# A change to a kernel

A Trainium2 kernel in raw Bass for eight cores. Each change is traced through the code before it is run; then its result is given, and at the end why.

## The inputs

From the reference program:

~~~python
kernel_name = 'mk_conv_preact_d1_conv_nchw128_79d41f'
_drawn_inputs = setup_inputs
def setup_inputs(seed: int = 0):
    np.random.seed(seed)
    _w = jnp.asarray
    def _rec_inputs():
        import jax
        import jax.numpy as jnp
        _gk = jax.random.key(seed)
        x = -8.268e-05 + 0.9999 * jax.random.normal(jax.random.fold_in(_gk, 1), (8, 128, 224, 224), jnp.float32)
        return x
    x = _rec_inputs()
    def _L0_conv_setup():
        import jax, jax.numpy as jnp
        import numpy as np
        WS = 7
        NUM_HEADS = 4
        key = jax.random.key(seed)
        k1, k2, k3 = jax.random.split(key, 3)
        B, C, H, W = (8, 128, 224, 224)
        x = jax.random.normal(k1, (B, C, H, W), dtype=jnp.float32)
        w_qkv = jax.random.normal(k2, (3 * C, C), dtype=jnp.float32) * C ** (-0.5)
        w_proj = jax.random.normal(k3, (C, C), dtype=jnp.float32) * C ** (-0.5)
        return {'x': x, 'w_qkv': w_qkv, 'w_proj': w_proj}
    _L0_conv_all = _L0_conv_setup()
    _L0_conv_in = {k: v for k, v in _L0_conv_all.items() if k in ('w_qkv', 'w_proj', )}
    del _L0_conv_all
    return {
        "x": x,
        "L0_conv_w_qkv": _L0_conv_in["w_qkv"],
        "L0_conv_w_proj": _L0_conv_in["w_proj"],
    }
def setup_inputs(seed=0):
    import zlib
    import numpy as np
    out = dict(_drawn_inputs(seed))
    spreads = {}
    factors = {}
    for name, (base, spread) in spreads.items():
        noise = np.random.default_rng([zlib.crc32(name.encode()), seed]).standard_normal(out[name].shape)
        drawn = base * np.exp(spread * noise) if base else spread * noise
        out[name] = jnp.asarray(drawn.astype(out[name].dtype))
    for name, factor in factors.items():
        out[name] = (out[name] * factor).astype(out[name].dtype)
    return out
~~~

## The kernel

This version passes the check below.

~~~python
import concourse.bass as bass
from concourse import mybir
from contextlib import ExitStack
FP32 = mybir.dt.float32
FP32R = mybir.dt.float32r
ALU = mybir.AluOpType
ACT = mybir.ActivationFunctionType
AX = mybir.AxisListType
WS = 7
N = WS * WS
NH = 4
GROUPS = 32
EPS = 1e-5
def window_attention_groupnorm_kernel(nc, x, w_qkv_t, w_proj_t, group_mean, out):
    P, PIXELS = x.shape
    C = P
    HD = C // NH
    SCALE = HD ** -0.5
    OCT = 8
    TOK = OCT * N
    UNIT = 2 * OCT
    UTOK = UNIT * N
    NUNIT = PIXELS // UTOK
    PAIRS = UNIT // 2
    PN = PAIRS * N
    HALF = P // 2
    UPS = 2
    STRIP = UPS * UTOK
    STRIPS = PIXELS // STRIP
    SLOTS = STRIPS // 2
    PIECES = STRIP // TOK
    COUNTS = PIXELS // TOK
    SLACK = HALF - N + 1
    BANK = 512
    RING = 2
    EXPS = 4
    assert NUNIT * UTOK == PIXELS and STRIPS * STRIP == PIXELS and STRIPS == 2 * SLOTS
    EARLY = 20
    EARLY_SHARE, LATE_SHARE = EARLY / STRIPS, (STRIPS - EARLY) / STRIPS
    WARM_COUNT, WARM_MEAN, WARM_COEF = 8, 1, 2
    LATE_STEPS = 4
    BETWEEN, VAR, DEV, GROUP_STEPS = 2, 3, 4, 6
    COEF_STEPS = 2
    PADS = 14
    LEAD = 2
    TAIL = NUNIT - 4
    LEAD_P = (LEAD + 2, LEAD + 5)
    VALUES_FROM, ATTEND_FROM = 1, 2
    ctx = ExitStack()
    with ctx:
        def sb(name, shape, dtype=FP32):
            return ctx.enter_context(nc.sbuf_tensor(name, shape, dtype))
        def pb(name, shape):
            return ctx.enter_context(nc.psum_tensor(name, shape, FP32))
        def sem(name):
            return ctx.enter_context(nc.semaphore(name))
        w_qkv = sb("w_qkv", [P, 3 * C])
        w_proj = sb("w_proj", [P, C])
        w_high = sb("w_high", [P, 2, C], FP32R)
        w_low = sb("w_low", [P, 2, C], FP32R)
        bias = sb("bias", [P, 2])
        group = sb("group", [P, P])
        bn = sb("bn", [P, COUNTS, 6])
        mv_early = sb("mv_early", [P, 2])
        mv_share = sb("mv_share", [P, 2])
        mv_late = sb("mv_late", [P, 2])
        mv = sb("mv", [P, 2])
        apart = sb("apart", [P, 1])
        between = sb("between", [P, 1])
        var = sb("var", [P, 1])
        minus_mean = sb("minus_mean", [P, 1])
        dev = sb("dev", [P, 1])
        spread = sb("spread", [P, 1])
        gvar = sb("gvar", [P, 1])
        minus_half = sb("minus_half", [P, 1])
        coef = sb("coef", [P, 2])
        pixels = sb("pixels", [P, SLOTS, STRIP])
        xn = sb("xn", [P, 2, UNIT, HALF])
        xn_high = sb("xn_high", [P, 2, UTOK], FP32R)
        xn_low = sb("xn_low", [P, 2, UTOK], FP32R)
        keys = sb("keys", [P, 2, UTOK + SLACK])
        queries = sb("queries", [P, 2, UTOK])
        values = sb("values", [P, RING, PAIRS, C])
        expd = sb("expd", [P, EXPS, NH, PN])
        att = sb("att", [P, RING, NH, PN])
        smax = sb("smax", [P, PN])
        half = sb("half", [P, 2, PN])
        den = sb("den", [P, 2, PN])
        rden = sb("rden", [P, 2, PN])
        att_out = sb("att_out", [P, 2, PAIRS, 2, N])
        ps_s = pb("ps_scores", [P, NH, BANK])
        ps_o = pb("ps_out", [P, 2, BANK])
        ps_even = pb("ps_even", [P, BANK])
        ps_odd = pb("ps_odd", [P, BANK])
        GCOL = BANK - 1
        s_w = sem("weights_loaded")
        s_pad = sem("pads_set")
        s_x = [sem(f"strip_loaded{i}") for i in range(SLOTS)]
        s_piece = [sem(f"last_counted_octet_loaded{i}") for i in range(PIECES)]
        s_st = [sem(f"strip_stored{i}") for i in range(SLOTS)]
        s_bn = sem("strip_counted")
        s_early = sem("early_stats_steps_done")
        s_gm = sem("group_mean_in_psum")
        s_c = sem("group_steps_done")
        s_gv = sem("group_var_in_psum")
        s_cp = sem("coef_steps_done")
        s_wh = sem("weights_high_ready")
        s_bias_ps = sem("bias_in_psum")
        s_bias = sem("bias_copied")
        s_last = sem("odd_late_attention_ready")
        s_tail = sem("late_octet_residual_added")
        s_xh = sem("unit_high_ready")
        s_k_ps = sem("octet_k_in_psum")
        s_q_ps = sem("octet_q_in_psum")
        s_v_ps = sem("octet_v_in_psum")
        s_s = sem("scores_in_psum")
        s_max = sem("max_ready")
        s_sub = sem("max_subtracted")
        s_e = sem("exp_ready")
        s_half = sem("half_sums_ready")
        s_den = sem("denominator_ready")
        s_r = sem("reciprocal_ready")
        s_o_ps = sem("attended_in_psum")
        s_p = [sem(f"octet{o}_projected") for o in range(2)]
        s_low = sem("unit_low_ready")
        s_xn = sem("unit_normalised")
        s_k_copied = [sem(f"octet{o}_k_copied") for o in range(2)]
        s_q_copied = [sem(f"octet{o}_q_copied") for o in range(2)]
        s_v_copied = [sem(f"octet{o}_v_copied") for o in range(2)]
        s_free = sem("scores_used")
        s_att = sem("attention_ready")
        s_o = sem("attended_copied")
        s_res = sem("octet_residual_added")
        s_warm = sem("strips_counted_so_far")
        s_mean = sem("channel_mean_ready")
        s_spread = sem("spread_ready")
        s_shift = sem("shift_ready")
        s_wl = sem("weights_low_ready")
        def need(eng, semaphore, value):
            if value > 0:
                eng.wait_ge(semaphore, value)
        def plain(ap):
            return ap.bitcast(FP32)
        def octet_pixels(g):
            return pixels[:, g // PIECES % SLOTS, g % PIECES * TOK:(g % PIECES + 1) * TOK]
        def unit_pixels(u):
            return pixels[:, u // UPS % SLOTS, u % UPS * UTOK:(u % UPS + 1) * UTOK]
        def by_window(ap):
            return ap.rearrange("p (w n) -> p w n", n=N)
        def unit_tokens(u):
            return xn[:, u % 2, :, 0:N]
        counted = list(range(SLOTS, STRIPS)) + list(range(SLOTS))
        def loads_before(s):
            return (2 if s < SLOTS else 3) - (s % SLOTS == counted[-1])
        def attended_banks(u):
            return ps_o if u < TAIL else ps_s[:, 2:4, :] if u % 2 else ps_s[:, 0:2, :]
        def projected_banks(u):
            return ps_s[:, 0:2, :] if u >= TAIL and u % 2 == 0 else ps_o
        def steps(stages, end=NUNIT):
            offsets = [offset for _, offset in stages]
            for t in range(-max(offsets), end):
                for stage, offset in stages:
                    if 0 <= t + offset < NUNIT:
                        stage(t + offset)
        block = ctx.enter_context(nc.Block())
        @block.sync
        def _(sp):
            def load(s):
                sp.dma_start(pixels[:, s % SLOTS, :],
                             x[:, s * STRIP:(s + 1) * STRIP]).then_inc(s_x[s % SLOTS], 16)
            for n, s in enumerate(counted[:-1]):
                need(sp, s_bn, n - SLOTS + 1)
                load(s)
                if n == 1:
                    sp.dma_start(w_qkv[:, :], w_qkv_t).then_inc(s_w, 16)
                    sp.dma_start(w_proj[:, :], w_proj_t).then_inc(s_w, 16)
                    sp.dma_start(group[:, :], group_mean).then_inc(s_w, 16)
            sp.wait_ge(s_bn, SLOTS)
            for o in range(PIECES):
                g = counted[-1] * PIECES + o
                sp.dma_start(octet_pixels(g), x[:, g * TOK:(g + 1) * TOK]).then_inc(s_piece[o], 16)
            sp.wait_ge(s_bn, STRIPS - 4).then_inc(s_warm, 1)
            sp.wait_ge(s_bn, STRIPS).then_inc(s_warm, 1)
            for s in range(STRIPS - UPS):
                if (s + 1) * UPS < TAIL:
                    sp.wait_ge(s_o_ps, LEAD + (s + 1) * UPS + 1)
                else:
                    sp.wait_ge(s_tail, 2)
                sp.dma_start(out[:, s * STRIP:(s + 1) * STRIP],
                             pixels[:, s % SLOTS, :]).then_inc(s_st[s % SLOTS], 16)
                if 0 < s <= SLOTS:
                    sp.wait_ge(s_st[s - 1], 16)
                    load(s - 1 + SLOTS)
            for u in range(TAIL, NUNIT):
                for o in range(2):
                    sp.wait_ge(s_tail, 2 * (u - TAIL + 1) + o + 1)
                    sp.dma_start(out[:, (2 * u + o) * TOK:(2 * u + o + 1) * TOK],
                                 octet_pixels(2 * u + o)).then_inc(s_st[u // UPS % SLOTS], 16)
            for slot in range(SLOTS):
                sp.wait_ge(s_st[slot], 16 * (1 + (2 * UPS if slot >= TAIL // UPS % SLOTS else 1)))
        @block.gpsimd
        def _(pool):
            pool.memset(xn[:, :, :, :], 0.0).then_inc(s_pad, 1)
            pool.memset(plain(xn_high[:, :, :]), 0.0).then_inc(s_pad, 1)
            pool.memset(plain(xn_low[:, :, :]), 0.0).then_inc(s_pad, 1)
            pool.memset(keys[:, :, :], 0.0).then_inc(s_pad, 1)
            pool.memset(queries[:, :, :], 0.0).then_inc(s_pad, 1)
            pool.memset(values[:, :, :, :], 0.0).then_inc(s_pad, 1)
            pool.memset(att[:, :, :, :], 0.0).then_inc(s_pad, 1)
            pool.memset(att_out[:, :, :, :, :], 0.0).then_inc(s_pad, 1)
            pool.memset(plain(w_high[:, :, :]), 0.0).then_inc(s_pad, 1)
            pool.memset(plain(w_low[:, :, :]), 0.0).then_inc(s_pad, 1)
            pool.memset(mv[:, :], 0.0).then_inc(s_pad, 1)
            pool.memset(spread[:, :], 0.0).then_inc(s_pad, 1)
            pool.memset(coef[:, :], 0.0).then_inc(s_pad, 1)
            pool.memset(minus_half[:, :], -0.5).then_inc(s_pad, 1)
            pool.wait_ge(s_pad, PADS)
            def low_part(u):
                pool.wait_ge(s_xh, u + 1)
                pool.tensor_tensor(xn_low[:, u % RING, :], unit_pixels(u), plain(xn_high[:, u % RING, :]),
                                   ALU.subtract).then_inc(s_low, 1)
            for u in range(RING):
                low_part(u)
            pool.wait_ge(s_bias_ps, 1)
            pool.wait_ge(s_c, GROUP_STEPS)
            pool.tensor_tensor(coef[:, 0:1], gvar[:, :], minus_half[:, :], ALU.pow).then_inc(s_cp, 1)
            pool.wait_ge(s_cp, 1)
            pool.tensor_tensor(coef[:, 1:2], minus_mean[:, :], coef[:, 0:1],
                               ALU.mult).then_inc(s_cp, 1)
            pool.wait_ge(s_cp, COEF_STEPS).then_inc(s_shift, 1)
            def sum_halves(u):
                a = expd[:, u % EXPS, :, :]
                pool.wait_ge(s_e, u + 1)
                need(pool, s_den, u)
                pool.tensor_tensor(half[:, :, :], a[:, 0:2, :], a[:, 2:4, :],
                                   ALU.add).then_inc(s_half, 1)
            def sum_heads(u):
                pool.wait_ge(s_half, u + 1)
                need(pool, s_r, u - 1)
                pool.tensor_tensor(den[:, u % 2, :], half[:, 0, :], half[:, 1, :],
                                   ALU.add).then_inc(s_den, 1)
            def normalise_attention(u):
                pool.wait_ge(s_r, u + 1)
                pool.wait_ge(s_o_ps, LEAD + u - RING + 1)
                pool.tensor_tensor(att[:, u % RING, :, :], expd[:, u % EXPS, :, :],
                                   rden[:, u % 2, :].unsqueeze(1).broadcast_to([P, NH, PN]),
                                   ALU.mult).then_inc(s_last if u == TAIL + 1 else s_att, 1)
            def next_low_part(u):
                if u >= RING:
                    low_part(u)
            steps([(sum_halves, -2), (sum_heads, -2), (next_low_part, 1), (normalise_attention, -3)])
            normalise_attention(NUNIT - 3)
            sum_halves(NUNIT - 2)
            sum_heads(NUNIT - 2)
            sum_halves(NUNIT - 1)
            sum_heads(NUNIT - 1)
            normalise_attention(NUNIT - 2)
        @block.scalar
        def _(act):
            def loaded(u):
                s = u // UPS
                act.wait_ge(s_x[s % SLOTS], 16 * loads_before(s))
            def high_part(u):
                loaded(u)
                act.wait_ge(s_k_ps, 2 * (LEAD + u - RING + 1))
                act.activation(xn_high[:, u % RING, :], unit_pixels(u), ACT.Copy).then_inc(s_xh, 1)
            for u in range(RING):
                high_part(u)
            act.wait_ge(s_w, 48)
            act.wait_ge(s_cp, 1)
            act.activation(w_high[:, :, :].rearrange("p a c -> p (a c)"), w_qkv[:, 0:2 * C],
                           ACT.Copy, scale=coef[:, 0:1]).then_inc(s_wh, 1)
            act.wait_ge(s_cp, COEF_STEPS)
            act.wait_ge(s_bias, 1)
            def next_high_part(u):
                if u >= RING:
                    high_part(u)
            def normalise(u):
                loaded(u)
                act.wait_ge(s_v_ps, 2 * (LEAD + u - RING + 1))
                act.activation(unit_tokens(u), by_window(unit_pixels(u)), ACT.Identity,
                               scale=coef[:, 0:1], bias=coef[:, 1:2]).then_inc(s_xn, 1)
            def copy_q(u, o, ps, copied):
                act.wait_ge(s_q_ps, 2 * (LEAD + u) + o + 1)
                act.wait_ge(s_s, LEAD + u - RING + 1)
                act.activation(queries[:, u % RING, o * TOK:(o + 1) * TOK], ps[:, 0:TOK],
                               ACT.Identity, bias=bias[:, 0:1]).then_inc(copied, 1)
            def copy_k(u, o, ps, copied):
                act.wait_ge(s_k_ps, 2 * (LEAD + u) + o + 1)
                act.wait_ge(s_s, LEAD + u - RING + 1)
                act.activation(keys[:, u % RING, o * TOK:(o + 1) * TOK], ps[:, 0:TOK],
                               ACT.Identity, bias=bias[:, 1:2]).then_inc(copied, 1)
            def copy_v(u, o, ps, copied):
                act.wait_ge(s_v_ps, 2 * (LEAD + u) + o + 1)
                act.wait_ge(s_o_ps, LEAD + u - RING + 1)
                act.activation(values[:, u % RING, o * PAIRS // 2:(o + 1) * PAIRS // 2, :],
                               ps[:, :].rearrange("p (a c) -> p a c", c=C),
                               ACT.Copy).then_inc(copied, 1)
            def copy_first_k(u):
                copy_k(u, 0, ps_even, s_k_copied[0])
            def copy_first_q(u):
                copy_q(u, 0, ps_odd, s_q_copied[0])
            def copy_second_q(u):
                copy_q(u, 1, ps_even, s_q_copied[1])
            def copy_first_v(u):
                copy_v(u, 0, ps_even, s_v_copied[0])
            def copy_second_v(u):
                copy_v(u, 1, ps_odd, s_v_copied[1])
            def copy_second_k(u):
                copy_k(u, 1, ps_odd, s_k_copied[1])
            def exp(u):
                a = expd[:, u % EXPS, :, :]
                act.wait_ge(s_sub, u + 1)
                act.activation(a, a, ACT.Exp, scale=-SCALE).then_inc(s_e, 1)
            def copy_attended(u):
                act.wait_ge(s_o_ps, LEAD + u + 1)
                act.wait_ge(s_p[1], LEAD_P[1] + u - 1)
                act.activation(att_out[:, u % 2, :, :, :].rearrange("p a j n -> p j a n"),
                               attended_banks(u)[:, :, 0:PN].rearrange("p j (a n) -> p j a n", n=N),
                               ACT.Copy).then_inc(s_o, 1)
            steps([(copy_first_k, 0), (copy_first_q, 0), (copy_second_q, 0), (copy_second_k, 0),
                   (normalise, -2), (next_high_part, 2), (copy_attended, -4), (exp, -1),
                   (copy_first_v, -2), (copy_second_v, -2)], NUNIT - 1)
            copy_first_k(NUNIT - 1)
            copy_first_q(NUNIT - 1)
            copy_second_q(NUNIT - 1)
            copy_second_k(NUNIT - 1)
            normalise(NUNIT - 3)
            copy_attended(NUNIT - 5)
            exp(NUNIT - 2)
            copy_first_v(NUNIT - 3)
            normalise(NUNIT - 2)
            copy_second_v(NUNIT - 3)
            exp(NUNIT - 1)
            copy_attended(NUNIT - 4)
            normalise(NUNIT - 1)
            copy_first_v(NUNIT - 2)
            copy_second_v(NUNIT - 2)
            copy_attended(NUNIT - 3)
            copy_first_v(NUNIT - 1)
            copy_second_v(NUNIT - 1)
            copy_attended(NUNIT - 2)
            copy_attended(NUNIT - 1)
        @block.tensor
        def _(pe):
            def keep_warm(matmuls):
                for _ in range(matmuls):
                    pe.matmul(ps_odd[:, 0:TOK], queries[:, 0, 0:C], queries[:, 0, 0:TOK],
                              start=True, stop=True)
            def normalisation():
                pe.wait_ge(s_warm, 1).then_inc(s_warm, -1)
                keep_warm(WARM_COUNT)
                pe.wait_ge(s_warm, 1).then_inc(s_warm, -1)
                keep_warm(WARM_MEAN)
                pe.wait_ge(s_mean, 1).then_inc(s_mean, -1)
                pe.matmul(ps_s[:, 0, GCOL:GCOL + 1], group[:, :], mv[:, 0:1], start=True,
                          stop=True).then_inc(s_gm, 1)
                pe.wait_ge(s_spread, 1).then_inc(s_spread, -1)
                pe.matmul(ps_s[:, 0, GCOL:GCOL + 1], group[:, :], spread[:, :], start=True,
                          stop=True).then_inc(s_gv, 1)
                keep_warm(WARM_COEF)
                pe.wait_ge(s_shift, 1).then_inc(s_shift, -1)
                for w in range(2):
                    mm = pe.matmul(ps_s[:, 1, GCOL - w:GCOL - w + 1], w_qkv[:, w * C:(w + 1) * C],
                                   coef[:, 1:2], start=True, stop=True)
                mm.then_inc(s_bias_ps, 1)
                pe.wait_ge(s_wl, 1).then_inc(s_wl, -1)
            def three_passes(ps, w, u, o):
                high = xn_high[:, u % RING, o * TOK:(o + 1) * TOK]
                low = xn_low[:, u % RING, o * TOK:(o + 1) * TOK]
                pe.matmul(ps[:, 0:TOK], w_high[:, w, :], high, start=True, stop=False)
                pe.matmul(ps[:, 0:TOK], w_high[:, w, :], low, start=False, stop=False)
                return pe.matmul(ps[:, 0:TOK], w_low[:, w, :], high, start=False, stop=True)
            def project_v(u, o, ps):
                for a in range(PAIRS // 2):
                    w = o * OCT + 2 * a
                    mm = pe.matmul(ps[:, a * C:(a + 1) * C],
                                   xn[:, u % 2, w:w + 2, :].rearrange("p j n -> p (j n)"),
                                   w_qkv[:, 2 * C:3 * C], start=True, stop=True)
                return mm
            def first_k(u):
                pe.wait_ge(s_low, 1).then_inc(s_low, -1)
                pe.wait_ge(s_v_copied[0], 1).then_inc(s_v_copied[0], -1)
                three_passes(ps_even, 1, u, 0).then_inc(s_k_ps, 1)
            def first_q(u):
                pe.wait_ge(s_v_copied[1], 1).then_inc(s_v_copied[1], -1)
                three_passes(ps_odd, 0, u, 0).then_inc(s_q_ps, 1)
            def second_q(u):
                pe.wait_ge(s_k_copied[0], 1).then_inc(s_k_copied[0], -1)
                three_passes(ps_even, 0, u, 1).then_inc(s_q_ps, 1)
            def second_k(u):
                pe.wait_ge(s_q_copied[0], 1).then_inc(s_q_copied[0], -1)
                three_passes(ps_odd, 1, u, 1).then_inc(s_k_ps, 1)
            def first_v(u):
                pe.wait_ge(s_xn, 1).then_inc(s_xn, -1)
                project_v(u, 0, ps_even).then_inc(s_v_ps, 1)
            def second_v(u):
                project_v(u, 1, ps_odd).then_inc(s_v_ps, 1)
            def copied(semaphore):
                pe.wait_ge(semaphore, 1).then_inc(semaphore, -1)
            def scores(u):
                pe.wait_ge(s_q_copied[1], 1).then_inc(s_q_copied[1], -1)
                pe.wait_ge(s_k_copied[1], 1).then_inc(s_k_copied[1], -1)
                pe.wait_ge(s_free, 1).then_inc(s_free, -1)
                for a in range(PAIRS):
                    for j in range(2):
                        t = (2 * a + j) * N
                        for h in range(NH):
                            rows = slice(h * HD, (h + 1) * HD)
                            mm = pe.matmul(ps_s[j * HALF:(j + 1) * HALF, h, a * N:(a + 1) * N],
                                           keys[rows, u % RING, t:t + HALF],
                                           queries[rows, u % RING, t:t + N], start=True, stop=True)
                mm.then_inc(s_s, 1)
            def attend_in(u, banks):
                for a in range(PAIRS):
                    for j in range(2):
                        rows = slice(j * HALF, j * HALF + N)
                        for h in range(NH):
                            mm = pe.matmul(banks[h * HD:(h + 1) * HD, j, a * N:(a + 1) * N],
                                           values[rows, u % RING, a, h * HD:(h + 1) * HD],
                                           att[rows, u % RING, h, a * N:(a + 1) * N],
                                           start=True, stop=True)
                mm.then_inc(s_o_ps, 1)
            def attend(u):
                pe.wait_ge(s_att, 1).then_inc(s_att, -1)
                pe.wait_ge(s_res, 2).then_inc(s_res, -2)
                attend_in(u, ps_o)
            def project(u, o, banks=ps_o):
                tokens = att_out[:, u % RING, :, :, :].rearrange("p a j n -> p (a j n)")
                pe.matmul(banks[:, o, 0:TOK], w_proj[:, :], tokens[:, o * TOK:(o + 1) * TOK],
                          start=True, stop=True).then_inc(s_p[o], 1)
            def project_first(u):
                pe.wait_ge(s_o, 1).then_inc(s_o, -1)
                project(u, 0)
            def project_second(u):
                project(u, 1)
            def step(turn, t):
                first_k(t)
                first_q(t)
                project_second(t - 5)
                second_q(t)
                second_k(t)
                with pe.If(turn >= ATTEND_FROM):
                    attend(t - 4)
                scores(t)
                with pe.If(turn >= VALUES_FROM):
                    first_v(t - 2)
                    second_v(t - 2)
                    project_first(t - 4)
            pe.wait_ge(s_w, 48)
            pe.wait_ge(s_pad, PADS)
            def given(semaphore, count):
                pe.wait_ge(s_pad, PADS).then_inc(semaphore, count)
            given(s_low, LEAD)
            given(s_xn, LEAD)
            given(s_k_copied[0], LEAD)
            given(s_q_copied[0], LEAD)
            given(s_q_copied[1], LEAD)
            given(s_k_copied[1], LEAD)
            given(s_v_copied[0], LEAD + 3)
            given(s_v_copied[1], LEAD + 3)
            given(s_free, LEAD + 1)
            given(s_att, LEAD)
            given(s_res, 2 * (LEAD + 1))
            given(s_o, LEAD_P[0])
            given(s_warm, 2)
            given(s_mean, 1)
            given(s_spread, 1)
            given(s_shift, 1)
            given(s_wl, 1)
            with pe.Fori(0, 2) as round_:
                normalisation()
                first = ATTEND_FROM - ATTEND_FROM * round_
                with pe.Fori(first, round_ * (NUNIT // 2 - ATTEND_FROM - 1) + ATTEND_FROM + 1) as turn:
                    step(turn, 0)
                    step(turn, 1)
            def project_late(u):
                pe.wait_ge(s_o, 1).then_inc(s_o, -1)
                project(u, 0, projected_banks(u))
                project(u, 1, projected_banks(u))
            project_second(TAIL - 1)
            with pe.Fori(0, 2) as late:
                pe.wait_ge(s_att, 1).then_inc(s_att, -1)
                pe.wait_ge(s_free, 1).then_inc(s_free, -1)
                attend_in(TAIL, attended_banks(TAIL))
                with pe.If(late < 1):
                    copied(s_v_copied[0])
                    first_v(NUNIT - 2)
                    copied(s_v_copied[1])
                    second_v(NUNIT - 2)
                pe.wait_ge(s_last, 1).then_inc(s_last, -1)
                attend_in(TAIL + 1, attended_banks(TAIL + 1))
                project_late(TAIL)
                with pe.If(late < 1):
                    copied(s_v_copied[0])
                    first_v(NUNIT - 1)
                    copied(s_v_copied[1])
                    second_v(NUNIT - 1)
                pe.wait_ge(s_res, 2).then_inc(s_res, -2)
                project_late(TAIL + 1)
                with pe.If(late < 1):
                    copied(s_v_copied[0])
                    copied(s_v_copied[1])
        @block.vector
        def _(dve):
            def aggregate(to, first, last):
                return dve.bn_aggr(
                    to, bn[:, first * PIECES:last * PIECES, :].rearrange("p a t -> p (a t)"))
            for n, s in enumerate(counted):
                if n < STRIPS - 1:
                    dve.wait_ge(s_x[s % SLOTS], 16 * (n // SLOTS + 1))
                for o in range(PIECES):
                    if n == STRIPS - 1:
                        dve.wait_ge(s_piece[o], 16)
                    ins = dve.bn_stats(bn[:, n * PIECES + o, :], octet_pixels(s * PIECES + o))
                ins.then_inc(s_bn, 1)
                if n == EARLY:
                    dve.wait_ge(s_bn, EARLY)
                    aggregate(mv_early[:, :], 0, EARLY).then_inc(s_early, 1)
                    dve.wait_ge(s_early, 1)
                    dve.tensor_scalar(mv_share[:, :], mv_early[:, :], EARLY_SHARE, None,
                                      ALU.mult).then_inc(s_early, 1)
            dve.wait_ge(s_bn, STRIPS)
            aggregate(mv_late[:, :], EARLY, STRIPS).then_inc(s_early, 1)
            dve.wait_ge(s_pad, PADS)
            dve.wait_ge(s_early, 3)
            dve.wait_ge(s_gm, 1)
            dve.scalar_tensor_tensor(mv[:, 0:1], mv_late[:, 0:1], LATE_SHARE, mv_share[:, 0:1], ALU.mult,
                                     ALU.add).then_inc(s_mean, 1)
            dve.tensor_tensor(apart[:, :], mv_early[:, 0:1], mv_late[:, 0:1],
                              ALU.subtract).then_inc(s_early, 1)
            dve.scalar_tensor_tensor(mv[:, 1:2], mv_late[:, 1:2], LATE_SHARE, mv_share[:, 1:2], ALU.mult,
                                     ALU.add).then_inc(s_c, 1)
            dve.wait_ge(s_early, LATE_STEPS)
            dve.scalar_tensor_tensor(between[:, :], apart[:, :], EARLY_SHARE * LATE_SHARE, apart[:, :],
                                     ALU.mult, ALU.mult).then_inc(s_c, 1)
            dve.wait_ge(s_c, BETWEEN)
            dve.tensor_tensor(var[:, :], between[:, :], mv[:, 1:2], ALU.add).then_inc(s_c, 1)
            dve.wait_ge(s_gm, 2)
            dve.wait_ge(s_c, VAR)
            dve.tensor_tensor(dev[:, :], mv[:, 0:1], ps_s[:, 0, GCOL:GCOL + 1],
                              ALU.subtract).then_inc(s_c, 1)
            dve.wait_ge(s_c, DEV)
            dve.wait_ge(s_gv, 1)
            dve.scalar_tensor_tensor(spread[:, :], dev[:, :], dev[:, :], var[:, :], ALU.mult,
                                     ALU.add).then_inc(s_spread, 1)
            dve.tensor_tensor(minus_mean[:, :], dev[:, :], mv[:, 0:1], ALU.subtract).then_inc(s_c, 1)
            dve.wait_ge(s_gv, 2)
            dve.tensor_scalar(gvar[:, :], ps_s[:, 0, GCOL:GCOL + 1], EPS, None, ALU.add).then_inc(s_c, 1)
            dve.wait_ge(s_wh, 1)
            dve.scalar_tensor_tensor(w_low[:, :, :].rearrange("p a c -> p (a c)"), w_qkv[:, 0:2 * C],
                                     coef[:, 0:1], plain(w_high[:, :, :]).rearrange("p a c -> p (a c)"),
                                     ALU.mult, ALU.subtract).then_inc(s_wl, 1)
            dve.wait_ge(s_bias_ps, 2)
            dve.tensor_scalar(bias[:, 0:1], ps_s[:, 1, GCOL:GCOL + 1], 1.0, None, ALU.mult)
            dve.tensor_scalar(bias[:, 1:2], ps_s[:, 1, GCOL - 1:GCOL], 1.0, None,
                              ALU.mult).then_inc(s_bias, 1)
            def max_of_heads(u):
                dve.wait_ge(s_s, LEAD + u + 1)
                need(dve, s_sub, u)
                dve.tensor_reduce(smax[:, :], ps_s[:, :, 0:PN].rearrange("p h n -> p n h"), AX.X,
                                  ALU.max).then_inc(s_max, 1)
            def subtract_max(u):
                dve.wait_ge(s_max, u + 1)
                need(dve, s_den, u - EXPS + 3)
                dve.tensor_tensor(expd[:, u % EXPS, :, :],
                                  smax[:, :].unsqueeze(1).broadcast_to([P, NH, PN]),
                                  ps_s[:, :, 0:PN], ALU.subtract).then_inc(s_sub, 1)
                dve.wait_ge(s_sub, u + 1).then_inc(s_free, 1)
            def reciprocal(u):
                dve.wait_ge(s_den, u + 1)
                dve.reciprocal(rden[:, u % 2, :], den[:, u % 2, :]).then_inc(s_r, 1)
            def add_residual(u, o):
                dve.wait_ge(s_p[o], LEAD_P[o] + u + 1)
                px = unit_pixels(u)[:, o * TOK:(o + 1) * TOK]
                add = dve.tensor_tensor(px, projected_banks(u)[:, o, 0:TOK], px, ALU.add)
                add.then_inc(s_res if u < TAIL - 1 else s_tail, 1)
            def add_first_residual(u):
                add_residual(u, 0)
            def add_second_residual(u):
                add_residual(u, 1)
            def normalise_last(u):
                dve.wait_ge(s_r, u + 1)
                dve.wait_ge(s_e, u + 1)
                dve.wait_ge(s_o_ps, LEAD + u - RING + 1)
                dve.tensor_tensor(att[:, u % RING, :, :], expd[:, u % EXPS, :, :],
                                  rden[:, u % 2, :].unsqueeze(1).broadcast_to([P, NH, PN]),
                                  ALU.mult).then_inc(s_last, 1)
            steps([(add_first_residual, -5), (add_second_residual, -5), (reciprocal, -2),
                   (max_of_heads, 0), (subtract_max, 0)])
            add_first_residual(TAIL - 1)
            add_second_residual(TAIL - 1)
            dve.wait_ge(s_tail, 2).then_inc(s_res, 2)
            reciprocal(NUNIT - 2)
            reciprocal(NUNIT - 1)
            add_first_residual(TAIL)
            add_second_residual(TAIL)
            dve.wait_ge(s_tail, 4).then_inc(s_free, 1)
            normalise_last(NUNIT - 1)
            add_first_residual(TAIL + 1)
            add_second_residual(TAIL + 1)
            dve.wait_ge(s_tail, 6).then_inc(s_res, 2)
            for u in range(TAIL + 2, NUNIT):
                add_first_residual(u)
                add_second_residual(u)
def kernel(x, L0_conv_w_qkv, L0_conv_w_proj):
    import numpy as np
    import concourse.bacc as bacc
    from concourse.bass_utils import run_bass_kernel_spmd
    x = np.asarray(x)
    B, C, H, W = x.shape
    windows = x.reshape(B, C, H // WS, WS, W // WS, WS).transpose(0, 1, 2, 4, 3, 5)
    windows = np.ascontiguousarray(windows).reshape(B, C, H * W)
    size = C // GROUPS
    shared = {
        "w_qkv_t": np.ascontiguousarray(np.asarray(L0_conv_w_qkv).T),
        "w_proj_t": np.ascontiguousarray(np.asarray(L0_conv_w_proj).T),
        "group_mean": np.kron(np.eye(GROUPS, dtype=np.float32),
                              np.full((size, size), 1.0 / size, np.float32)),
    }
    maps = [{"x": windows[b], **shared} for b in range(B)]
    nc = bacc.Bacc("TRN2", target_bir_lowering=False, num_devices=B)
    args = [nc.dram_tensor(n, a.shape, FP32, kind="ExternalInput").ap() for n, a in maps[0].items()]
    out = nc.dram_tensor("out", windows.shape[1:], FP32, kind="ExternalOutput").ap()
    window_attention_groupnorm_kernel(nc, *args, out)
    r = run_bass_kernel_spmd(nc, maps, core_ids=list(range(B)))
    y = np.stack([r.results[b]["out"] for b in range(B)])
    y = y.reshape(B, C, H // WS, W // WS, WS, WS).transpose(0, 1, 2, 4, 3, 5)
    return np.ascontiguousarray(y).reshape(B, C, H, W)
~~~

## The check

Each version is built for the chip and then run in the instruction-level simulator with its race detector on. The run must end, and the outputs must be finite and agree with the reference within bounds. A version can fail by a data race, a semaphore race, a deadlock, NaN or inf, wrong values, a read of memory that it has not written, or a refusal by the build. The simulator fills memory that was never written with NaN and refuses most reads of bytes that still belong to an earlier tile.

## Change 1, to the kernel above

~~~diff
--- before.py
+++ after.py
@@ -35,13 +35,13 @@
     RING = 2
     EXPS = 4
     assert NUNIT * UTOK == PIXELS and STRIPS * STRIP == PIXELS and STRIPS == 2 * SLOTS
-    EARLY = 20
+    EARLY = 26
     EARLY_SHARE, LATE_SHARE = EARLY / STRIPS, (STRIPS - EARLY) / STRIPS
     WARM_COUNT, WARM_MEAN, WARM_COEF = 8, 1, 2
     LATE_STEPS = 4
     BETWEEN, VAR, DEV, GROUP_STEPS = 2, 3, 4, 6
     COEF_STEPS = 2
-    PADS = 14
+    PADS = 15
     LEAD = 2
     TAIL = NUNIT - 4
     LEAD_P = (LEAD + 2, LEAD + 5)
@@ -56,6 +56,8 @@
             return ctx.enter_context(nc.semaphore(name))
         w_qkv = sb("w_qkv", [P, 3 * C])
         w_proj = sb("w_proj", [P, C])
+        w_proj_high = sb("w_proj_high", [P, C], FP32R)
+        w_proj_low = sb("w_proj_low", [P, C], FP32R)
         w_high = sb("w_high", [P, 2, C], FP32R)
         w_low = sb("w_low", [P, 2, C], FP32R)
         bias = sb("bias", [P, 2])
@@ -87,7 +89,8 @@
         half = sb("half", [P, 2, PN])
         den = sb("den", [P, 2, PN])
         rden = sb("rden", [P, 2, PN])
-        att_out = sb("att_out", [P, 2, PAIRS, 2, N])
+        att_high = sb("att_out_high", [P, 2, PAIRS, 2, N], FP32R)
+        att_low = sb("att_out_low", [P, 2, PAIRS, 2, N], FP32R)
         ps_s = pb("ps_scores", [P, NH, BANK])
         ps_o = pb("ps_out", [P, 2, BANK])
         ps_even = pb("ps_even", [P, BANK])
@@ -107,6 +110,9 @@
         s_wh = sem("weights_high_ready")
         s_bias_ps = sem("bias_in_psum")
         s_bias = sem("bias_copied")
+        s_ph = sem("output_weights_high_ready")
+        s_pl = sem("output_weights_low_ready")
+        s_oh = sem("attended_high_ready")
         s_last = sem("odd_late_attention_ready")
         s_tail = sem("late_octet_residual_added")
         s_xh = sem("unit_high_ready")
@@ -207,7 +213,8 @@
             pool.memset(queries[:, :, :], 0.0).then_inc(s_pad, 1)
             pool.memset(values[:, :, :, :], 0.0).then_inc(s_pad, 1)
             pool.memset(att[:, :, :, :], 0.0).then_inc(s_pad, 1)
-            pool.memset(att_out[:, :, :, :, :], 0.0).then_inc(s_pad, 1)
+            pool.memset(plain(att_high[:, :, :, :, :]), 0.0).then_inc(s_pad, 1)
+            pool.memset(plain(att_low[:, :, :, :, :]), 0.0).then_inc(s_pad, 1)
             pool.memset(plain(w_high[:, :, :]), 0.0).then_inc(s_pad, 1)
             pool.memset(plain(w_low[:, :, :]), 0.0).then_inc(s_pad, 1)
             pool.memset(mv[:, :], 0.0).then_inc(s_pad, 1)
@@ -215,6 +222,9 @@
             pool.memset(coef[:, :], 0.0).then_inc(s_pad, 1)
             pool.memset(minus_half[:, :], -0.5).then_inc(s_pad, 1)
             pool.wait_ge(s_pad, PADS)
+            pool.wait_ge(s_ph, 1)
+            pool.tensor_tensor(w_proj_low[:, :], w_proj[:, :], plain(w_proj_high[:, :]),
+                               ALU.subtract).then_inc(s_pl, 1)
             def low_part(u):
                 pool.wait_ge(s_xh, u + 1)
                 pool.tensor_tensor(xn_low[:, u % RING, :], unit_pixels(u), plain(xn_high[:, u % RING, :]),
@@ -264,9 +274,10 @@
                 loaded(u)
                 act.wait_ge(s_k_ps, 2 * (LEAD + u - RING + 1))
                 act.activation(xn_high[:, u % RING, :], unit_pixels(u), ACT.Copy).then_inc(s_xh, 1)
+            act.wait_ge(s_w, 48)
+            act.activation(w_proj_high[:, :], w_proj[:, :], ACT.Copy).then_inc(s_ph, 1)
             for u in range(RING):
                 high_part(u)
-            act.wait_ge(s_w, 48)
             act.wait_ge(s_cp, 1)
             act.activation(w_high[:, :, :].rearrange("p a c -> p (a c)"), w_qkv[:, 0:2 * C],
                            ACT.Copy, scale=coef[:, 0:1]).then_inc(s_wh, 1)
@@ -315,11 +326,11 @@
             def copy_attended(u):
                 act.wait_ge(s_o_ps, LEAD + u + 1)
                 act.wait_ge(s_p[1], LEAD_P[1] + u - 1)
-                act.activation(att_out[:, u % 2, :, :, :].rearrange("p a j n -> p j a n"),
+                act.activation(att_high[:, u % 2, :, :, :].rearrange("p a j n -> p j a n"),
                                attended_banks(u)[:, :, 0:PN].rearrange("p j (a n) -> p j a n", n=N),
-                               ACT.Copy).then_inc(s_o, 1)
+                               ACT.Copy).then_inc(s_oh, 1)
             steps([(copy_first_k, 0), (copy_first_q, 0), (copy_second_q, 0), (copy_second_k, 0),
-                   (normalise, -2), (next_high_part, 2), (copy_attended, -4), (exp, -1),
+                   (normalise, -2), (copy_attended, -4), (next_high_part, 2), (exp, -1),
                    (copy_first_v, -2), (copy_second_v, -2)], NUNIT - 1)
             copy_first_k(NUNIT - 1)
             copy_first_q(NUNIT - 1)
@@ -426,9 +437,13 @@
                 pe.wait_ge(s_res, 2).then_inc(s_res, -2)
                 attend_in(u, ps_o)
             def project(u, o, banks=ps_o):
-                tokens = att_out[:, u % RING, :, :, :].rearrange("p a j n -> p (a j n)")
-                pe.matmul(banks[:, o, 0:TOK], w_proj[:, :], tokens[:, o * TOK:(o + 1) * TOK],
-                          start=True, stop=True).then_inc(s_p[o], 1)
+                def tokens(part):
+                    flat = part[:, u % RING, :, :, :].rearrange("p a j n -> p (a j n)")
+                    return flat[:, o * TOK:(o + 1) * TOK]
+                pe.matmul(ps_o[:, o, 0:TOK], w_proj_high[:, :], tokens(att_high), start=True, stop=False)
+                pe.matmul(ps_o[:, o, 0:TOK], w_proj_low[:, :], tokens(att_high), start=False, stop=False)
+                pe.matmul(ps_o[:, o, 0:TOK], w_proj_high[:, :], tokens(att_low), start=False,
+                          stop=True).then_inc(s_p[o], 1)
             def project_first(u):
                 pe.wait_ge(s_o, 1).then_inc(s_o, -1)
                 project(u, 0)
@@ -448,6 +463,7 @@
                     second_v(t - 2)
                     project_first(t - 4)
             pe.wait_ge(s_w, 48)
+            pe.wait_ge(s_pl, 1)
             pe.wait_ge(s_pad, PADS)
             def given(semaphore, count):
                 pe.wait_ge(s_pad, PADS).then_inc(semaphore, count)
@@ -575,6 +591,13 @@
                 px = unit_pixels(u)[:, o * TOK:(o + 1) * TOK]
                 add = dve.tensor_tensor(px, projected_banks(u)[:, o, 0:TOK], px, ALU.add)
                 add.then_inc(s_res if u < TAIL - 1 else s_tail, 1)
+            def low_of_attended(u):
+                dve.wait_ge(s_oh, u + 1)
+                dve.wait_ge(s_p[1], LEAD_P[1] + u - 1)
+                dve.tensor_tensor(att_low[:, u % 2, :, :, :].rearrange("p a j n -> p j a n"),
+                                  ps_o[:, :, 0:PN].rearrange("p j (a n) -> p j a n", n=N),
+                                  plain(att_high[:, u % 2, :, :, :]).rearrange("p a j n -> p j a n"),
+                                  ALU.subtract).then_inc(s_o, 1)
             def add_first_residual(u):
                 add_residual(u, 0)
             def add_second_residual(u):
@@ -587,7 +610,7 @@
                                   rden[:, u % 2, :].unsqueeze(1).broadcast_to([P, NH, PN]),
                                   ALU.mult).then_inc(s_last, 1)
             steps([(add_first_residual, -5), (add_second_residual, -5), (reciprocal, -2),
-                   (max_of_heads, 0), (subtract_max, 0)])
+                   (low_of_attended, -4), (max_of_heads, 0), (subtract_max, 0)])
             add_first_residual(TAIL - 1)
             add_second_residual(TAIL - 1)
             dve.wait_ge(s_tail, 2).then_inc(s_res, 2)
~~~

### Trace

1. The diff, in order.
 - `EARLY = 26`: the `bn` split, `EARLY_SHARE`, `LATE_SHARE`.
 - `PADS = 15`: target of `s_pad`.
 - New SBUF: `w_proj_high`, `w_proj_low`, `att_high`, `att_low` (all FP32R). `att_out` is gone.
 - New semaphores: `s_ph`, `s_pl`, `s_oh`.
 - Pool: two memsets replace one; `w_proj_low` is computed after `s_ph`, then `s_pl` is raised.
 - ACT: the `s_w` wait moves up, `w_proj_high` is copied, `copy_attended` writes `att_high` and raises `s_oh` instead of `s_o`, and it moves before `next_high_part`.
 - PE: `project` makes three passes into `ps_o`; new wait on `s_pl`.
 - DVE: `low_of_attended` reads `ps_o` and `att_high`, writes `att_low`, raises `s_o`; it joins `steps` at offset -4.

2. Constants: PIXELS = 224*224 = 50176, UTOK = 784, NUNIT = 64, TAIL = 60, STRIPS = 32, SLOTS = 16, PIECES = 4, COUNTS = 128.

3. Statistics. At `n == EARLY` = 26 the wait `dve.wait_ge(s_bn, EARLY)` is met by strips n = 0..25, already issued. `aggregate(mv_early, 0, 26)` covers 104 entries, and the late call takes entries 104 to 127. Shares are 26/32 and 6/32, matching the weights. The `s_early` increments are unchanged in number: two early, one late, one `apart`, so `LATE_STEPS = 4` holds. Closed.

4. Pads. There were 14 memsets; one went and two came, so 15 reach `PADS`. Closed.

5. Space, in floats per partition.
 - Weights: 384 + 128 + 256 + 256 + 256 = 1280. Bias, group and bn: 2 + 128 + 768. The small statistics and coefs: 18. Running 2196.
 - `pixels` 25088 gives 27284. `xn` 2048, `xn_high` and `xn_low` 3136 give 32468. `keys` 1600, `queries` 1568, `values` 2048 give 37684.
 - `expd` 6272, `att` 3136 give 47092. `smax` 392, then `half`, `den`, `rden` 2352 give 49836. The two attended tensors, 3136, give 52972.
 - That is 211888 bytes against about 208 KiB = 212992, which the Trainium skill's SBUF page gives as usable. The margin is about 1,000 bytes. The 14 small tensors hold 80 bytes; rounded to 32 each they take 448, a growth of 368. It still fits.

6. Does startup cycle? SP issues the weights at n == 1, with no dependence on ACT. ACT: `wait_ge(s_w, 48)`, writes `w_proj_high`, `s_ph` = 1. Pool: after its pads waits `s_ph`, writes `w_proj_low`, `s_pl` = 1. PE waits `s_pl` before round 0. ACT's `high_part(0)` needs `s_k_ps` >= 2, from round 0 of PE, which runs on given counts. No cycle. PE's read of both weight parts is covered through `s_pl`, and the pool's read of `w_proj` through `s_ph`.

7. Operand legality. `low_of_attended` has one PSUM input (`ps_o`) and one SBUF input, within the one-PSUM-input rule of the Trainium skill's PSUM page. Its patterns have three free dims at most (2, 8, 49). The FP32R matmul operands pair FP32R with FP32R, with 392 moving columns. Nothing is refused here.

8. Middle trip, t = 10. PE: `attend(6)` into `ps_o`, then `scores(10)`. ACT: the four copies of unit 10, `normalise(8)`, `copy_attended(6)`, so `s_oh` = 7. DVE: residuals of 5, `reciprocal(8)`, `low_of_attended(6)` needing `s_oh` >= 7, then `max_of_heads(10)`. `attend(6)` stands ahead of `scores(10)` on PE and needs only `s_att` of unit 6 and the residuals of unit 5, so DVE is not blocking itself. Pool's `normalise_attention(6)` ran at its step 9. Moving `copy_attended` before `next_high_part(12)` delays `s_xh` only behind `attend(6)`, which does not need unit 12. No cycle.

9. Can ACT and DVE collide on the `ps_o` banks? `dve.wait_ge(s_oh, u + 1)` puts the DVE read after the completed ACT read. `project_first(6)` writes bank 0 only after `s_o`, which DVE raises on completion. The waits order all three.

10. Reuse of `att_high` and `att_low` slots. Both writers wait `s_p[1] >= LEAD_P[1] + u - 1` = u + 6. Unit u-2's `project_second` is increment number 7 + (u-2) + 1 = u + 6. That matmul comes after the PE's `s_o` wait for u-2, hence after DVE's read of `att_high` in that slot. Closed.

11. How many `s_o` tokens does the PE loop take? Round 0 runs turn 2 only: two `project_first`. Round 1 runs turns 0..31, with `turn >= VALUES_FROM` for 1..31: 62. The total is 64. `given(s_o, LEAD_P[0])` supplies 4, so units 0..59 must supply 60.

12. Who raises `s_o` now? Only `low_of_attended`. DVE's `steps` uses the default end of 64, so `low_of_attended` at -4 runs for u = 0..59: 60 increments. At t = 63 unit 59 depends on ACT's `copy_attended(NUNIT - 5)`, which is present. The loop balances exactly, with nothing left.

13. The tail. `project_late(u)` begins with `pe.wait_ge(s_o, 1).then_inc(s_o, -1)`, four times: units 60 and 61 in late 0, 62 and 63 in late 1. Is there any DVE call for units 60..63? After `steps` DVE has `add_first_residual(TAIL - 1)` and `add_second_residual(TAIL - 1)`, the `s_tail` wait, two `reciprocal`, the residuals of 60, `normalise_last` and later residuals. No `low_of_attended` is there. ACT's `copy_attended(60)` to `copy_attended(63)` raise `s_oh`, which only `low_of_attended` waits on. So `s_o` is 0 and stays 0.

14. Following the stall. PE's late 0 does `attend_in(60)` into `ps_s[:, 0:2, :]`, `first_v(62)`, `second_v(62)`, then `attend_in(61)` after `s_last`, then stops in `project_late(60)` at `s_o`. DVE stops in `add_first_residual(60)`, needing `s_p[0]` >= 4 + 61 = 65, while 64 have been raised. SP stops at `wait_ge(s_tail, 3)` for unit 60, after `s_tail` reached 2. ACT cannot finish either: `copy_first_v(63)` needs `first_v(63)`, which PE issues after the stalled call. Nobody can raise `s_o`.

15. A second fault lies behind it. `project(u, o, banks=ps_o)` ignores `banks` and writes `ps_o`, while `add_residual` reads `projected_banks(u)`, that is `ps_s[:, 0:2, :]` for units 60 and 62. Those residuals would add unprojected contents. `low_of_attended` likewise reads only `ps_o`, whereas the late units also use `ps_s`. Neither is reached, since PE stops first.

16. Weighing. The main loop's semaphores, banks and slots close, and the space sum fits narrowly. The late units lose their only source of `s_o`, on every schedule, before the bank mismatch can matter. The forecast is a hang at unit 60's projection, with PE, DVE, ACT and SP waiting for ever.

Verdict before the run: it deadlocks (chance of passing: 2 in 100).

### Result

The version deadlocked.

~~~text
DeadlockException: Deadlock detected!
simulate(): machine quiescent with 7 timeline(s) still parked — deadlock:
  The program has branches, so an instruction said to be still to come may never run.
  Core 0: PE is stuck at I-3389 (EventSemaphore, just before kernel.py:443): attended_copied (Sem176) is 0 and must be >= 1. Everything found on this core that adds to it has run; DVE I-4599 (TensorTensor, kernel.py:597) is the last in program order.
  Core 0: DVE is stuck at I-4617 (TensorTensor, kernel.py:592): octet0_projected (Sem164) is 64 and must be >= 65. PE I-3392 (Matmult, kernel.py:445) would add 1, but comes 3 instructions after I-3389, where PE is stuck; 1 more instruction would add to it.
  Core 0: PL is stuck at I-4652 (EventSemaphore, just after kernel.py:255): barrier_Pool_Activation_PE_DVE_SP_gather (Sem96) is 0 and must be >= 4. ACT I-4643 (Drain, just after kernel.py:329) would add 1, but comes 9 instructions after I-2809, where ACT is stuck; 3 more instructions would add to it.
  Core 0: SP is stuck at I-201 (DMACopy, kernel.py:203): late_octet_residual_added (Sem151) is 2 and must be >= 3. DVE I-4617 (TensorTensor, kernel.py:592) would add 1, but DVE is stuck at it; 7 more instructions would add to it.
  Core 0: ACT is stuck at I-2809 (EventSemaphore, just before kernel.py:307): octet_v_in_psum (Sem155) is 130 and must be >= 131. PE I-3316 (Matmult, kernel.py:388) adds 1 on each pass of its loop, and PE is stuck in that loop at I-3389; 3 more instructions would add to it.
~~~

## Trying a fix

Step 13 found this fault: `attended_copied` is 0 at PE's I-3389, and DVE's 4599 was its last increment. DVE needs `low_of_attended` for units 60 to 63, each before that unit's residual. Step 15's two bank slips, in `project` and `low_of_attended`, are mended too.

~~~diff
--- before.py
+++ after.py
@@ -441,7 +441,7 @@
                     flat = part[:, u % RING, :, :, :].rearrange("p a j n -> p (a j n)")
                     return flat[:, o * TOK:(o + 1) * TOK]
-                pe.matmul(ps_o[:, o, 0:TOK], w_proj_high[:, :], tokens(att_high), start=True, stop=False)
-                pe.matmul(ps_o[:, o, 0:TOK], w_proj_low[:, :], tokens(att_high), start=False, stop=False)
-                pe.matmul(ps_o[:, o, 0:TOK], w_proj_high[:, :], tokens(att_low), start=False,
+                pe.matmul(banks[:, o, 0:TOK], w_proj_high[:, :], tokens(att_high), start=True, stop=False)
+                pe.matmul(banks[:, o, 0:TOK], w_proj_low[:, :], tokens(att_high), start=False, stop=False)
+                pe.matmul(banks[:, o, 0:TOK], w_proj_high[:, :], tokens(att_low), start=False,
                           stop=True).then_inc(s_p[o], 1)
             def project_first(u):
@@ -596,5 +596,5 @@
                 dve.wait_ge(s_p[1], LEAD_P[1] + u - 1)
                 dve.tensor_tensor(att_low[:, u % 2, :, :, :].rearrange("p a j n -> p j a n"),
-                                  ps_o[:, :, 0:PN].rearrange("p j (a n) -> p j a n", n=N),
+                                  attended_banks(u)[:, :, 0:PN].rearrange("p j (a n) -> p j a n", n=N),
                                   plain(att_high[:, u % 2, :, :, :]).rearrange("p a j n -> p j a n"),
                                   ALU.subtract).then_inc(s_o, 1)
@@ -617,12 +617,15 @@
             reciprocal(NUNIT - 2)
             reciprocal(NUNIT - 1)
+            low_of_attended(TAIL)
             add_first_residual(TAIL)
             add_second_residual(TAIL)
             dve.wait_ge(s_tail, 4).then_inc(s_free, 1)
             normalise_last(NUNIT - 1)
+            low_of_attended(TAIL + 1)
             add_first_residual(TAIL + 1)
             add_second_residual(TAIL + 1)
             dve.wait_ge(s_tail, 6).then_inc(s_res, 2)
             for u in range(TAIL + 2, NUNIT):
+                low_of_attended(u)
                 add_first_residual(u)
                 add_second_residual(u)
~~~

DVE now raises `s_o` 64 times, which with 4 given meets PE's 64 loop takes and 4 late ones. Each late call waits only for an `attend_in` that PE issues before the matching projection, so no cycle appears. The calls for 61 to 63 follow the previous unit's residual, which orders the tokens and slots. Projections now land where the residuals read. A race in the late units, hidden by the deadlock, remains the chief risk, though their waits close. Chance of passing: 88 in 100.

The patched version passed the check.

The run bears out that the deadlock is cured: units 60 to 63 get both halves of the split and nothing is given up. The bank hunks were not tested alone, and the patched version was not run on a chip. `low_of_attended(TAIL + 1)` could, by the waits in the code, also stand before `normalise_last(NUNIT - 1)`; that order was not run. The forecast's "waits only for an `attend_in`" is false: each late call also has `dve.wait_ge(s_p[1], LEAD_P[1] + u - 1)`.

## Why change 1 failed

The rule comes from the code: the increments must add as much as all the consuming waits take. Before the change `copy_attended` itself ended in `.then_inc(s_o, 1)`, and ACT calls it for the late units after its `steps`, so the same calls that filled `att_out` also supplied `project_late`.

A chip would hang too, since the semaphore count is the same there; not run.

The trace in hindsight. Steps 11 to 14 decided it, and they hold; the message confirms the stuck values that step 14 gives.

Step 5's sum recounts to 52972 floats, 211888 bytes; the build ran, which settles that space sufficed. Its 32-byte rounding was a guess.

The second fault of step 15 is real in the code, though no run showed it. The patched version does not have it, since `project` writes `banks` and `low_of_attended` reads `attended_banks(u)`.

To carry over. When a change moves a semaphore's increment from one engine to another, count the new increments against every consuming wait, including the units handled after the main loop.
